# A change to a kernel

A Trainium2 kernel in raw Bass. Each change is traced through the code before it is run; then its result is given, and at the end why.

## The inputs

From the reference program:

~~~python
kernel_name = 'mk_gnn_ffn_d2_gnn_r8_8fb75c'
~~~

The reference program's inputs, by name, type and shape:

~~~text
x: float32 [1250, 512]
src: int32 [20000]
dst: int32 [20000]
edge_weight: float32 [20000]
L0_gnn_eps: float32 []
L0_gnn_W1: float32 [512, 1024]
L0_gnn_b1: float32 [1024]
L0_gnn_g1: float32 [1024]
L0_gnn_be1: float32 [1024]
L0_gnn_W2: float32 [1024, 512]
L0_gnn_b2: float32 [512]
L0_gnn_g2: float32 [512]
L0_gnn_be2: float32 [512]
L0_ffn_gate_w: float32 [1, 512, 8]
L0_ffn_experts: float32 [8, 512, 512]
L1_gnn_weight: float32 [512, 512]
L1_ffn_rw: float32 [7, 512]
L1_ffn_rb: float32 [7]
L1_ffn_w1: float32 [8, 512, 2048]
L1_ffn_b1: float32 [8, 2048]
L1_ffn_w2: float32 [8, 2048, 512]
L1_ffn_b2: float32 [8, 512]
~~~

## The kernel

This version passes the check below. Parts that the changes do not touch are left out, as marked.

~~~python
from contextlib import ExitStack
import numpy as np
import concourse.bass as bass
from concourse import mybir
F32 = mybir.dt.float32
F32R = mybir.dt.float32r
F16 = mybir.dt.float16
BF16 = mybir.dt.bfloat16
I32 = mybir.dt.int32
ACT = mybir.ActivationFunctionType
ALU = mybir.AluOpType
X = mybir.AxisListType.X
N = 1250
D = 512
TR = 125
NT = N // TR
EVEN_ROWS = 112
KD = D // 128
# ... lines 19 to 23 left out
SET = 3
# ... lines 25 to 39 left out
PLACES = 160
NP = NE * PLACES
CH = PLACES // 2
NG = NP // 128
# ... lines 44 to 66 left out
def shape_constants():
    c = np.zeros((128, C_END), np.float32)
# ... lines 69 to 92 left out
    digits = np.zeros((128, DG_END), np.float32)
    tried = np.zeros((128, len(SHIFTS) + 1), np.float32)
    for r, s in enumerate(SHIFTS):
# ... lines 96 to 132 left out
    def wait(self, n=None):
        self.engine.wait_ge(self.semaphore, self.n if n is None else n)
    def then(self, ins):
        n = self.mark(ins)
        self.wait()
        return n
# ... lines 139 to 143 left out
def phase_adjacency(nc, sem, g):
    RING = 3
# ... lines 146 to 165 left out
    E = room("column_onehot", [EB, RING, SET_PAIRS, COLUMNS], F32)
    L = room("low_onehot", [EB, RING, SET_PAIRS, 128], F32)
    LW = room("low_weighted", [EB, RING, SET_PAIRS, 128], F32)
# ... lines 169 to 194 left out
    var = sem("a_var")
    dev = sem("a_dev")
# ... lines 197 to 223 left out
    def bank(n, which):
        return g.psum[:, 2 * (n % RING) + which, 0:SET * COLUMNS]
    def piece(n, which, j):
        return g.psum[:, 2 * (n % RING) + which, j * COLUMNS:(j + 1) * COLUMNS]
# ... lines 228 to 235 left out
    with nc.Block() as block:
        @block.sync
        def _(sp):
# ... lines 239 to 246 left out
            for i in range(0, NT, 2):
                sp.dma_start(g.x_rows[0:EVEN_ROWS, i:i + 2, :], x_tiles[0:EVEN_ROWS, i:i + 2, :]).then_inc(g.x_loaded, 16)
            sp.dma_start(g.x_rows[EVEN_ROWS:TR, :, :], x_tiles[EVEN_ROWS:TR, :, :]).then_inc(g.x_loaded, 16)
        @block.vector
        def _(v):
            s = g.steps.on(v)
            s.mark(v.memset(g.zeros[:, :], 0.0))
# ... lines 254 to 256 left out
            s.then(v.tensor_scalar(win_i[:, :], raw_i[:, 1, :], float(WIN_MUL), 0.0, ALU.mult, ALU.add))
# ... lines 258 to 262 left out
            for a in range(4):
                at.spread = s.mark(v.tensor_scalar(spread[:, a, :], g.ones[0:EQ, 0:NW], extent[:, a:a + 1], None,
                                                   ALU.mult))
            v.wait_ge(src_loaded, 16)
            s.then(v.tensor_scalar(scaled_i[:, :], raw_i[:, 0, :], float(SRC_MUL), float(16 << SRC_SHIFT),
                                   ALU.mult, ALU.add))
            s.then(v.tensor_single_scalar(high_i[:, :], scaled_i[:, :], SRC_SHIFT, ALU.logical_shift_right))
            s.mark(v.scalar_tensor_tensor(out=keylow[:, 1, :], in0=high_i[:, :], scalar=-float(TR),
                                          in1=raw_i[:, 0, :], op0=ALU.mult, op1=ALU.add))
            s.then(v.scalar_tensor_tensor(out=part_key[:, :], in0=win_i[:, :], scalar=float(KEY - WIN),
                                          in1=raw_i[:, 1, :], op0=ALU.mult, op1=ALU.add))
            at.keyed = s.mark(v.scalar_tensor_tensor(out=keylow[:, 0, :], in0=high_i[:, :], scalar=float(WIN),
                                                     in1=part_key[:, :], op0=ALU.mult, op1=ALU.add))
# ... lines 276 to 279 left out
            s.then(v.scalar_tensor_tensor(out=meets[:, :], in0=ext[:, 1], scalar=g.rowno[0:NW, :],
                                          in1=meets1[:, :], op0=ALU.is_ge, op1=ALU.mult))
            s.mark(v.scalar_tensor_tensor(out=pick[:, 0, :], in0=meets[:, :], scalar=-256.0,
                                          in1=g.blkno[0:NW, :], op0=ALU.mult, op1=ALU.add))
            s.then(v.tensor_tensor(pick[:, 1, :], meets[:, :], g.blkno[0:NW, :], ALU.mult))
# ... lines 285 to 288 left out
            at.diag = s.mark(v.tensor_scalar(diag[:, :], g.ident[0:NW, 0:NW], lohi[:, 0:1], None, ALU.mult))
# ... lines 290 to 293 left out
            at.chosen = s.mark(v.tensor_tensor(
                chosen[:, :, :, :].rearrange("q h u w -> q (h u) w"),
                g.psum[0:EQ, 2, 0:NW].unsqueeze(1).to_broadcast(shape),
                g.slot_at[0:EQ, :].unsqueeze(2).to_broadcast(shape), ALU.is_equal))
# ... lines 298 to 303 left out
            first = [v.alloc_register(f"v_first{j}") for j in range(SET)]
# ... lines 305 to 311 left out
            for n in range(NSETS):
                pairs = pairs_of(n)
                windows = slice(n * SET, n * SET + pairs // SLOTS)
                if n == 0:
                    v.wait_ge(pair_copied, LOW_COPIED)
                if n >= RING:
                    v.wait_ge(used, n - RING + 1)
                shape = [EB, pairs, 128]
                v.tensor_tensor(L[:, n % RING, 0:pairs], g.lows[0:EB, :].unsqueeze(1).to_broadcast(shape),
                                g.pair_low[:, windows, :].rearrange("p w u -> p (w u)").unsqueeze(2).to_broadcast(shape),
                                ALU.is_equal).then_inc(low_made, 1)
                if n == 0:
                    v.wait_ge(turned, KEY_PICKED)
                    s.then(v.tensor_tensor(g.pair_key[:, :, :].rearrange("p w u -> p u w"),
                                           picked(PICK_KEY).rearrange("p (u w) -> p u w", u=SLOTS),
                                           g.w2k[0:EB, :].unsqueeze(1).to_broadcast([EB, SLOTS, NW]), ALU.subtract))
# ... lines 328 to 330 left out
                v.tensor_tensor(E[:, n % RING, 0:pairs], g.columns[0:EB, :].unsqueeze(1).to_broadcast(shape),
                                g.pair_key[:, windows, :].rearrange("p w u -> p (w u)").unsqueeze(2).to_broadcast(shape),
                                ALU.is_equal).then_inc(column_made, 1)
                v.reg_mov(need, m)
                with v.Fori(0, extra[n % LOAD]) as k:
                    lo = load_first(v, first, n)
# ... lines 337 to 351 left out
                if n in TILE_SET:
# ... lines 353 to 355 left out
                    v.bn_stats(g.stats[:, i, :], g.x_rows[:, i, :]).then_inc(stat, 1)
                if n == DEV_SET - 1:
                    s.mark(v.tensor_scalar(g.eps0[:, :], g.eps0[:, :], 1.0, None, ALU.add))
                    v.wait_ge(stat, NT)
                    for t in range(NT):
                        v.bn_aggr(g.meanvar[:, t, :], g.stats[:, t, :]).then_inc(var, 1)
            v.wait_ge(dev, 1)
            s.then(v.reciprocal(g.rstd[:, :], g.dev[:, :]))
            s.then(v.scalar_tensor_tensor(out=g.shift[:, :], in0=g.meanvar[:, :, 0], scalar=-1.0, in1=g.rstd[:, :],
                                          op0=ALU.mult, op1=ALU.mult))
# ... lines 366 to 368 left out
        def _(t):
            t.sem_inc(more_used, 2)
            t.sem_inc(drained, 2 * RING)
# ... lines 372 to 378 left out
            rows = [keylow[:, 0, :], keylow[:, 1, :], wraw[:, :]]
            for a, of in enumerate(rows):
# ... lines 381 to 392 left out
            for to, of in ((PICK_LOW, rows[1]), (PICK_KEY, rows[0]), (PICK_WEIGHT, rows[2])):
# ... lines 394 to 401 left out
            for n in range(NSETS):
# ... lines 403 to 409 left out
                if n in TILE_SET:
# ... lines 411 to 419 left out
                    for k in range(KD):
                        ins = t.transpose(g.psum[:, 6, k * TR:(k + 1) * TR], g.x_rows[:, i, k * 128:(k + 1) * 128],
# ... lines 422 to 433 left out
                for q in range(pairs):
                    t.matmul(piece(n, 0, q // SLOTS), ones_of(L[:, n % RING, q, :]), ones_of(E[:, n % RING, q, :]),
                             start=q == 0, stop=False, skip_group_check=True)
                by_scalar = (SET_PAIRS - HERE) * n
                for q in range(pairs):
# ... lines 439 to 442 left out
                    ins = t.matmul(piece(n, 1, q // SLOTS), LW[:, n % RING, q, :], E[:, n % RING, q, :],
# ... lines 444 to 455 left out
                for which in range(2):
                    ins = t.matmul(bank(n, which)[:, 0:128], g.zeros[0:EB, :], g.zeros[0:EB, :], start=False, stop=True,
# ... lines 458 to 460 left out
        def _(q):
            q.wait_ge(pair_copied, WEIGHT_COPIED)
            for n in range(NSETS):
                pairs = pairs_of(n)
                q.wait_ge(low_made, n + 1)
                if n >= RING:
                    q.wait_ge(used, n - RING + 1)
                for p in range(pairs - HERE, pairs):
                    w, u = n * SET + p // SLOTS, p % SLOTS
                    q.tensor_scalar(LW[:, n % RING, p, :], L[:, n % RING, p, :], g.pair_w[:, w, u:u + 1], None,
                                    ALU.mult).then_inc(weighted_here, 1)
        @block.scalar
        def _(a):
            def drain(n):
                a.wait_ge(summed, n + 1)
                windows = pairs_of(n) // SLOTS
                columns = slice(n * SET * WIN, (n * SET + windows) * WIN)
# ... lines 478 to 490 left out
            first = [a.alloc_register(f"a_first{j}") for j in range(SET)]
            m = a.alloc_register("more_weighted_blocks")
            a.reg_mov(m, 1)
            for n in range(NSETS):
# ... lines 495 to 498 left out
                if n >= RING:
                    a.wait_ge(used, n - RING + 1)
                for q in range(pairs - HERE):
                    w, u = n * SET + q // SLOTS, q % SLOTS
                    a.activation(LW[:, n % RING, q, :], L[:, n % RING, q, :], ACT.Copy,
                                 scale=g.pair_w[:, w, u:u + 1]).then_inc(weighted, 1)
                with a.Fori(0, extra[n % LOAD]) as k:
                    lo = load_first(a, first, n)
# ... lines 507 to 516 left out
                    a.wait_ge(x_gated, i)
                    a.activation(xT[:, :, :], g.psum[:, 6, 0:KD * TR].rearrange("p (k c) -> p k c", k=KD),
                                 ACT.Copy).then_inc(x_copied, 1)
                if n == DEV_SET:
                    a.wait_ge(var, NT)
                    a.activation(g.dev[:, :], g.meanvar[:, :, 1], ACT.Sqrt, bias=g.eps_col[0:TR, :]).then_inc(dev, 1)
                if n >= 1:
                    drain(n - 1)
            drain(NSETS - 1)
class NormSteps:
    LAG = 2
# ... lines 528 to 547 stand in the diff
        self.base = -NT
    def next_rows(self):
        self.base += NT
        return self
    def after(self, t):
        return self.base + t + 1
def deviation(a, g, sems, t):
    a.wait_ge(sems.var, sems.after(t))
    a.activation(g.dev[:, t:t + 1], g.meanvar[:, t, 1:2], ACT.Sqrt, bias=g.eps_col[0:TR, :]).then_inc(sems.dev, 1)
def norm_rows(a, g, to, t):
    return a.activation(to[:, t, :], g.x_rows[:, t, :], ACT.Identity, bias=g.shift[:, t:t + 1],
                        scale=g.rstd[:, t:t + 1])
def cut_products(t, out, stat, mov, start, stop, again=False):
    t.matmul(out, stat[0], mov[0], start=start, stop=False, skip_group_check=again)
    t.matmul(out, stat[0], mov[1], start=False, stop=False, skip_group_check=again)
    return t.matmul(out, stat[1], mov[0], start=False, stop=stop, skip_group_check=again)
def bn_scale_shift(v, s, g, var, dev, n, mean, var_ap, bias, gamma, beta, scale, shift, scratch):
    v.tensor_scalar(scratch[0], var_ap, EPS, None, ALU.add).then_inc(var, 1)
    s.then(v.tensor_tensor(scratch[1], mean, bias, ALU.add))
    s.then(v.tensor_tensor(scratch[1], bias, scratch[1], ALU.subtract))
    v.wait_ge(dev, n)
    s.then(v.reciprocal(scratch[3], scratch[2]))
    s.then(v.tensor_tensor(scale, scratch[3], gamma, ALU.mult))
    s.then(v.tensor_tensor(scratch[1], scratch[1], scale, ALU.mult))
def phase_gnn0(nc, sem, g):
# ... lines 573 to 576 left out
    R = g.rows_cut
# ... lines 578 to 591 left out
    r_hi = sem("g0_rhi")
    r_lo = sem("g0_rlo")
    residual = sem("g0_residual")
    scaled = sem("g0_scaled")
    normed = sem("g0_normed")
# ... lines 597 to 618 left out
    def r_at(k, part):
        return R[:, NT - 1 - k, part, :]
# ... lines 621 to 626 left out
    def W2_cut(k, part):
        return W2_first[:, k, part, :] if k < 2 else W2_rest[:, k - 2, part, :]
    with nc.Block() as block:
# ... lines 630 to 643 left out
        def _(q):
            for t in range(NT):
                q.wait_ge(normed, t + 1)
                q.tensor_tensor(g.x_rows[:, t, :], g.x_rows[:, t, :], g.xn[:, t, :], ALU.add).then_inc(residual, 1)
# ... lines 648 to 651 left out
            q.tensor_tensor(g.gate_part[:, :, :], by_tile, g.rstd[:, :].unsqueeze(2).to_broadcast(shape),
                            ALU.mult).then_inc(gate_step, 1)
            q.tensor_tensor(g.gate_base[:, :, :], g.shift[:, :].unsqueeze(2).to_broadcast(shape),
                            gate_sum.unsqueeze(1).to_broadcast(shape), ALU.mult).then_inc(gate_step, 1)
# ... lines 656 to 661 left out
        def _(a):
# ... lines 663 to 668 left out
            def drain1(m):
# ... lines 670 to 672 left out
                for b, (lo, hi) in enumerate(BLOCKS):
                    a.activation(g.h1[:, m, lo:hi], g.psum[:, bank1(m, b), 0:hi - lo], ACT.Relu,
                                 bias=bn.shift[:, m:m + 1], scale=bn.scale[:, m:m + 1]).then_inc(m1_drained, 1)
# ... lines 676 to 688 left out
            for i, (b, k) in enumerate(order0):
# ... lines 690 to 692 left out
                if b == 0:
                    norm_rows(a, g, g.xn, k).then_inc(normed, 1)
                    a.wait_ge(normed, k + 1)
                    a.activation(r_at(k, 0), g.xn[:, k, :], ACT.Identity).then_inc(r_hi, 1)
# ... lines 697 to 714 left out
        def _(t):
            for i, (b, k) in enumerate(order0):
# ... lines 717 to 719 left out
                if b == 0:
                    t.wait_ge(r_lo, k + 1)
                t.wait_ge(cut, i + 1)
                for d in range(KD):
                    ps = g.psum[:, bank0(b, d), 0:hi - lo]
                    f = slice(d * 128, (d + 1) * 128)
# ... lines 726 to 737 left out
            for m in range(KH0):
# ... lines 739 to 743 left out
                for b, (lo, hi) in enumerate(BLOCKS):
                    if m == 0 and b == 2:
                        t.wait_ge(lo_cut, 3 * KD)
                    for k in range(KD):
                        ins = cut_products(t, g.psum[:, bank1(m, b), 0:hi - lo],
# ... lines 749 to 751 left out
            for i, (b, k) in enumerate(order2):
# ... lines 753 to 761 left out
                for d in range(KD):
                    f = slice(d * 128, (d + 1) * 128)
                    ins = cut_products(t, g.psum[:, bank2(b, d), 0:hi - lo], (W2_cut(k, 0)[:, f], W2_cut(k, 1)[:, f]),
# ... lines 765 to 767 left out
                if k == KH0 - 1:
                    t.matmul(g.psum[:, bank2(b, 3), 0:2], g.zeros[:, :], g.zeros[:, 0:2], start=False,
                             stop=True, skip_group_check=True).then_inc(m2_summed, 1)
        @block.vector
        def _(v):
# ... lines 773 to 790 left out
            def norm1(m):
                v.wait_ge(m1_summed, m + 1)
                for b, (lo, hi) in enumerate(BLOCKS):
                    s.mark(v.bn_stats(bn.stats[:, b, :], g.psum[:, bank1(m, b), 0:hi - lo]))
                s.wait()
                s.then(v.bn_aggr(bn.mv[:, :], bn.stats[:, 0:3, :]))
                c = slice(m, m + 1)
# ... lines 798 to 800 left out
                v.tensor_tensor(bn.shift[:, c], bn.b[:, c], g.be1v[:, c], ALU.add).then_inc(m1_scaled, 1)
# ... lines 802 to 814 left out
            for t in range(NT):
                v.wait_ge(r_hi, t + 1)
                v.tensor_tensor(r_at(t, 1), g.xn[:, t, :], r_at(t, 0).bitcast(F32), ALU.subtract).then_inc(r_lo, 1)
            for t in range(NT):
                v.wait_ge(r_lo, t + 1)
                v.wait_ge(residual, t + 1)
                v.tensor_scalar(g.xn[:, t, :], g.xn[:, t, :], g.eps0[0:TR, :], None, ALU.mult).then_inc(scaled, 1)
# ... lines 822 to 838 left out
            for b, (lo, hi) in enumerate(BLOCKS):
                for d in range(KD):
                    v.wait_ge(m2_drained, KD * b + d + 1)
                    s.mark(v.bn_stats(bn.stats[:, d * 3 + b, :], g.yT[:, d, lo:hi]))
            s.wait()
            for d in range(KD):
                s.mark(v.bn_aggr(bn.mv4[:, d, :], bn.stats[:, 3 * d:3 * d + 3, :]))
# ... lines 846 to 849 left out
            v.tensor_tensor(bn.shift[:, 0:KD], bn.b[:, 0:KD], g.be2v[:, :], ALU.add).then_inc(m2_scaled, 1)
# ... lines 851 to 856 left out
def project(g):
    def produce(t, i, out):
        c = slice(i * TR, (i + 1) * TR)
        for k in range(KD):
            ins = cut_products(t, out, (g.gthi[:, k, c], g.gtlo[:, k, c]),
# ... lines 862 to 880 left out
        ins = t.transpose(g.psum[0:TR, turn_bank(i) + 1, j * TR:(j + 1) * TR],
                          g.A1T[0:TR, r, (c0 + j) * TR:(c0 + j + 1) * TR], g.ident[0:TR, 0:TR])
# ... lines 883 to 892 left out
def phase_route(nc, sem, g, produce, rows):
# ... lines 894 to 933 left out
    added = sem("c_added")
    stats = g.norm.next_rows()
    normed = sem("c_normed")
# ... lines 937 to 959 left out
    with nc.Block() as block:
        @block.vector
        def _(v):
            s = g.steps.on(v)
            lo, hi = BLOCKS[0]
            for d in range(KD // 2, KD):
                at.scaled = s.mark(v.tensor_scalar(g.yT[:, d, lo:hi], g.yT[:, d, lo:hi], g.bn.scale[:, d:d + 1],
                                                   g.bn.shift[:, d:d + 1], ALU.mult, ALU.add))
# ... lines 968 to 971 left out
            norm = NormSteps(v, s, g, stats)
            for i in range(NT + NormSteps.LAG):
                if i < NT:
                    v.wait_ge(produced, i + 1)
                    v.tensor_tensor(g.x_rows[:, i, :], g.x_rows[:, i, :], g.psum[0:TR, i % 4, :],
                                    ALU.add).then_inc(added, 1)
                    v.wait_ge(added, i + 1)
# ... lines 979 to 983 left out
                norm.step(i)
            def cut_rest(e, i):
                half = slice(i % 2 * 256, (i % 2 + 1) * 256)
# ... lines 987 to 990 left out
            v.wait_ge(stats.ready, stats.after(NT - 1))
            s.wait()
            s.mark(v.tensor_tensor(gates[:, :, :], gates[:, :, :], g.rstd[:, :].unsqueeze(2).to_broadcast(shape),
                                   ALU.mult))
            s.then(v.tensor_tensor(gate_shift[:, :, :], g.shift[:, :].unsqueeze(2).to_broadcast(shape),
                                   g.x_gates[:, NT * NE:(NT + 1) * NE].unsqueeze(1).to_broadcast(shape), ALU.mult))
            s.then(v.tensor_tensor(gates[:, :, :], gates[:, :, :], gate_shift[:, :, :], ALU.add))
            s.then(v.tensor_scalar(plan[:, :, :], gates[:, :, :], FLOOR, None, ALU.max))
            for i in range(SINKHORN):
# ... lines 1000 to 1002 left out
                s.then(v.reciprocal(rcol[:, :], g.psum[0:TR, 6, 0:NE]))
                s.then(v.tensor_tensor(plan[:, :, :], plan[:, :, :], rcol[:, :].unsqueeze(1).to_broadcast([TR, NT, NE]),
                                       ALU.mult))
                s.then(v.tensor_reduce(rowsum[:, :], plan[:, :, :], X, ALU.add))
                s.then(v.reciprocal(rrow[:, :], rowsum[:, :]))
                s.then(v.tensor_tensor(plan[:, :, :], plan[:, :, :], rrow[:, :].unsqueeze(2).to_broadcast([TR, NT, NE]),
                                       ALU.mult))
            at.planned = s.mark(v.tensor_copy(P16[:, :, :, :], plan[:, :, :].unsqueeze(3).to_broadcast(
                [TR, NT, NE, 16])))
            v.wait_ge(moved, SINKHORN + 2)
            for r, shift in enumerate(SHIFTS):
# ... lines 1014 to 1024 left out
                v.tensor_scalar(enough[:, :], count[:, :], g.digits[:, DG_TOP + r:DG_TOP + r + 1], float(2**shift),
                                ALU.is_ge, ALU.mult).then_inc(to_count, 1)
# ... lines 1027 to 1030 left out
            at.threshold = s.mark(v.tensor_scalar(diag[:, :], g.first16[:, :], bits[:, :].bitcast(F32), None, ALU.mult))
            v.wait_ge(back, 1)
            least = g.psum[0:TR, 7, 0:NE].unsqueeze(2).to_broadcast([TR, NE, NT])
# ... lines 1034 to 1038 left out
            def running():
                s.then(v.tensor_tensor_scan(flat(rank[:, :, :]), g.not_first_tile[0:TR, :],
                                            g.psum[0:TR, 6, 0:NE * NT], 0.0, ALU.mult, ALU.add))
# ... lines 1042 to 1044 left out
            s.then(v.tensor_scalar(need[:, :], need[:, :], -1.0, float(TOP), ALU.mult, ALU.add))
            s.then(v.tensor_tensor(rank[:, :, :], rank[:, :, :], need[:, :].unsqueeze(2).to_broadcast([TR, NE, NT]),
                                   ALU.is_le))
            s.then(v.tensor_tensor(rank[:, :, :], rank[:, :, :], equal[:, :, :], ALU.mult))
            s.then(v.tensor_tensor(chosen[:, :, :], above[:, :, :], rank[:, :, :], ALU.add))
            at.active = s.mark(v.scalar_tensor_tensor(out=active[:, :, :], in0=by_expert, scalar=0.5,
                                                      in1=chosen[:, :, :], op0=ALU.is_gt, op1=ALU.mult))
            s.then(v.tensor_reduce(is_out[:, :], chosen[:, :, :].rearrange("p e t -> p t e"), X, ALU.add))
            s.then(v.tensor_scalar(is_out[:, :], is_out[:, :], 1.0, None, ALU.add))
            s.then(v.reciprocal(is_out[:, :], is_out[:, :]))
            v.wait_ge(back, 3)
            running()
            s.then(v.tensor_tensor(rank[:, :, :], rank[:, :, :],
                                   g.place0[0:TR, :].unsqueeze(2).to_broadcast([TR, NE, NT]), ALU.add))
            s.then(v.tensor_tensor(rank[:, :, :], rank[:, :, :], active[:, :, :], ALU.mult))
# ... lines 1060 to 1066 left out
            s.then(v.tensor_tensor(hot_group[:, :, :], digits[:, 1, :].unsqueeze(2).to_broadcast([TR, NT, NG]),
                                   tables16[0:TR, C_G - C_Q:C_TOKEN - C_Q].unsqueeze(1).to_broadcast([TR, NT, NG]),
                                   ALU.is_equal))
            numbers = tables[0:TR, C_TOKEN - C_Q:].rearrange("p (t a) -> p t a", a=2)
            s.mark(v.tensor_tensor(token_part[:, :, :, :], hot_group[:, :, :].unsqueeze(3).to_broadcast([TR, NT, NG, 2]),
                                   numbers.unsqueeze(2).to_broadcast([TR, NT, NG, 2]), ALU.mult))
            at.hot = s.mark(v.tensor_tensor(hot_place[:, :, :], digits[:, 0, :].unsqueeze(2).to_broadcast([TR, NT, 128]),
                                            tables16[0:TR, 0:128].unsqueeze(1).to_broadcast([TR, NT, 128]),
                                            ALU.is_equal))
            s.mark(v.scalar_tensor_tensor(out=g.share[:, :], in0=place[:, :], scalar=1.0, in1=is_out[:, :],
                                          op0=ALU.min, op1=ALU.mult))
# ... lines 1078 to 1082 left out
        def _(t):
# ... lines 1084 to 1096 left out
            for i in range(NT):
# ... lines 1098 to 1102 left out
                if i >= 4:
                    t.wait_ge(added, i - 3)
# ... lines 1105 to 1111 left out
            t.wait_ge(added, NT)
# ... lines 1113 to 1157 left out
        def _(a):
            def apply(b, d):
                lo, hi = BLOCKS[b]
                a.activation(g.yT[:, d, lo:hi], g.yT[:, d, lo:hi], ACT.Relu, bias=g.bn.shift[:, d:d + 1],
# ... lines 1162 to 1169 left out
            for i in range(NT + 2):
                j = i - 2
                if i < NT:
                    deviation(a, g, stats, i)
# ... lines 1174 to 1176 left out
                if 0 <= j < NT:
                    a.wait_ge(stats.ready, stats.after(j))
                    norm_rows(a, g, rows, j).then_inc(normed, 1)
# ... lines 1180 to 1193 left out
        def _(sp):
            for e in range(2):
                sp.dma_start(g.eraw[:, e], g.experts[e].rearrange("(k p) d -> p k d", p=128)).then_inc(
                    g.w_loaded[e], 16)
            sp.dma_start(tables[:, :], g.consts_d[:, C_Q:C_END]).then_inc(tables_in, 16)
            for t in range(NT):
                sp.wait_ge(normed, t + 1)
                sp.dma_start(g.c_d[t * TR:(t + 1) * TR, :], g.c_rows[:, t, :]).then_inc(g.c_stored, 16)
            for e in range(2):
                sp.wait_ge(w_lo, len(SHIFTS) * (e + 1))
                sp.dma_start(g.eraw[:, e], g.experts[e + 2].rearrange("(k p) d -> p k d", p=128)).then_inc(
# ... lines 1205 to 1210 stand in the diff
        self.lo_cut = sem("g1_lo")
        self.used = sem("g1_used")
# ... lines 1213 to 1219 stand in the diff
        if i >= self.RING:
            a.wait_ge(self.used, i - self.RING + 1)
        a.activation(g.a1hi[:, i % self.RING, 0:hi - lo], g.A1T[0:TR, k, lo:hi], ACT.Copy).then_inc(self.hi_cut, 1)
    def scalar_drain(self, a, b):
        g, (lo, hi) = self.g, BLOCKS[b]
        a.wait_ge(self.summed, b + 1)
# ... lines 1226 to 1234 stand in the diff
        g, (b, k) = self.g, self.order[i]
        lo, hi = BLOCKS[b]
        v.wait_ge(self.hi_cut, i + 1)
        v.tensor_tensor(g.a1lo[:, i % self.RING, 0:hi - lo], g.A1T[0:TR, k, lo:hi],
                        g.a1hi[:, i % self.RING, 0:hi - lo].bitcast(F32), ALU.subtract).then_inc(self.lo_cut, 1)
    def vector_drain(self, v, b):
        g, (lo, hi) = self.g, BLOCKS[b]
        for d in range(KD):
            v.wait_ge(self.t_hi, b * KD + d + 1)
# ... lines 1244 to 1268 stand in the diff
                         stop=True, skip_group_check=True).then_inc(self.summed, 1)
def phase_experts(nc, sem, g):
    turned = sem("x_turned")
    x_hi = sem("x_hi")
    x_lo = sem("x_lo")
    w_hi = sem("x_whi")
    w_lo = sem("x_wlo")
# ... lines 1276 to 1282 stand in the diff
    normed = sem("x_normed")
    r_hi = sem("x_rhi")
    r_lo = sem("x_rlo")
    w2_in = sem("x_w")
    wt = sem("x_wt")
    wt_hi = sem("x_wt_hi")
    wt_lo = sem("x_wt_lo")
    gather = Gather1(sem, g)
    def arrival(i):
        return i if i < 2 else 1 + i // 2
    def cut_buffers(e):
        return (g.ewhi0, g.ewlo0) if e % 2 == 0 else (g.ewhi1, g.ewlo1)
    with nc.Block() as block:
        @block.gpsimd
        def _(q):
            q.wait_ge(g.c_stored, 16 * NT)
            for i in range(NG):
                q.indirect_dma_start(g.g_rows[:, i, :], None, g.c_d[:, :],
                                     bass.IndirectOffsetOnAxis(ap=g.token_of[:, i:i + 1], axis=0),
                                     bounds_check=N - 1, oob_is_err=False).then_inc(back[arrival(i)], 16)
            for i in range(4):
                q.wait_ge(stored[i], 16 * 4)
            q.wait_ge(x_lo, NG)
# ... lines 1306 to 1312 stand in the diff
                if c % 2 == 0 and 4 <= c // 2 + 3 < NE:
                    e = c // 2 + 3
                    sp.wait_ge(w_lo, e - 3)
                    sp.dma_start(g.eraw[:, e % 2], g.experts[e].rearrange("(k p) d -> p k d", p=128)).then_inc(
                        g.w_loaded[e % 2], 16)
                if c == NG:
                    sp.wait_ge(x_lo, NG)
                    sp.dma_start(g.W_rows[:, :, :], g.gnn1_weight.rearrange("(o p) d -> p o d", p=128)).then_inc(w2_in, 16)
                sp.wait_ge(copied, c + 1)
                sp.dma_start(g.results_d[c * CH:(c + 1) * CH, :], g.y_rows[:, c % 4, :]).then_inc(stored[c % 4], 16)
        @block.scalar
        def _(a):
# ... lines 1325 to 1334 left out
            for e in range(NE):
                if 1 <= e < NE - 1:
                    cut_w(e + 1)
                for h in range(2):
                    c = 2 * e + h
                    a.wait_ge(summed, c + 1)
                    if c >= 4:
                        a.wait_ge(stored[c % 4], 16 * (c // 4))
                    a.activation(g.y_rows[:, c % 4, :], g.psum[0:CH, 4 + c % 4, :], ACT.Copy).then_inc(copied, 1)
                    if c + 2 < NG:
                        cut_x(c + 2)
# ... lines 1346 to 1358 stand in the diff
        @block.vector
        def _(v):
            def cut_w(e):
                hi, lo = cut_buffers(e)
                v.wait_ge(w_hi, e - 1)
                v.tensor_tensor(lo[:, :, :], g.eraw[:, e % 2], hi[:, :, :].bitcast(F32),
                                ALU.subtract).then_inc(w_lo, 1)
            s = g.steps.on(v)
            def cut_x(i):
                v.wait_ge(x_hi, i + 1)
                c = slice(i * 128, (i + 1) * 128)
                v.tensor_tensor(g.gxlo[:, :, c], g.psum[:, i % 4, :].rearrange("p (k c) -> p k c", k=KD),
                                g.gxhi[:, :, c].bitcast(F32), ALU.subtract).then_inc(x_lo, 1)
            cut_x(0)
            cut_x(1)
            for e in range(NE):
                if 1 <= e < NE - 1:
                    cut_w(e + 1)
                for i in (2 * e + 2, 2 * e + 3):
                    if i < NG:
                        cut_x(i)
            for k in range(KD):
                v.wait_ge(wt_hi, k + 1)
# ... lines 1382 to 1400 stand in the diff
            def turn_x(i):
                t.wait_ge(back[arrival(i)], 16 if i < 2 else 32)
                if i >= 4:
                    t.wait_ge(x_lo, i - 3)
                for k in range(KD):
                    ins = t.transpose(g.psum[:, i % 4, k * 128:(k + 1) * 128],
                                      g.g_rows[:, i, k * 128:(k + 1) * 128], g.ident[:, :])
                ins.then_inc(turned, 1)
            turn_x(0)
            turn_x(1)
            for e in range(NE):
# ... lines 1412 to 1414 left out
                for h in range(2):
# ... lines 1416 to 1420 left out
                    at = slice(c * CH, (c + 1) * CH)
                    for k in range(KD):
                        ins = cut_products(t, g.psum[0:CH, 4 + c % 4, :], (g.gxhi[:, k, at], g.gxlo[:, k, at]),
                                           (hi[:, k, :], lo[:, k, :]), k == 0, k == KD - 1)
                    ins.then_inc(summed, 1)
                    if c + 2 < NG:
                        turn_x(c + 2)
            t.wait_ge(w2_in, 16)
            for k in range(KD):
                for o in range(KD):
                    ins = t.transpose(g.psum[:, k, o * 128:(o + 1) * 128],
                                      g.W_rows[:, o, k * 128:(k + 1) * 128], g.ident[:, :])
# ... lines 1433 to 1439 stand in the diff
FORMS = 20
WFORMS = 18
def tree_buffers(nc, g, low, middle, high):
    room = Room(nc, low)
    xf_at = room.next
    g.xf = room("f_xT", [128, KD, NPAD], F32)
    over = Room(nc, xf_at)
    g.w2hi = over("w2_hi", [128, 2, 2, D], F32R)
    g.w2lo = over("w2_lo", [128, 2, 2, D], F32R)
    g.b2b = over("b2_by_token", [128, 2, D], F32)
    room.next = max(room.next, over.next)
# ... lines 1451 to 1458 left out
        hi = room(f"w1_forms_hi{n}", [128, WFORMS, 128], F32R)
        at = room.next
        lo = room(f"w1_forms_lo{n}", [128, WFORMS, 128], F32R)
# ... lines 1462 to 1484 left out
def counts(names):
    return {name: i + 1 for i, name in enumerate(names.split())}
def phase_tree(nc, sem, g, produce, rows):
    LAG = 3
# ... lines 1489 to 1494 left out
    added = sem("f_added")
    stats = g.norm.next_rows()
    normed = sem("f_normed")
# ... lines 1498 to 1537 left out
    FORM_AT = {form: i for i, form in enumerate(FORM_ORDER)}
    SUMS = counts("A B F8 E F16 F F1 F5 H I F6 C F11 F7 F18 G F15 F10 F3 F14 F9 F13 F17 F4 F19 F2 F12")
    PART_AT = {name: 2 + i for i, name in enumerate("HICGEFAB")}
# ... lines 1541 to 1570 left out
    def tile_blocks(i):
        return [b for b, (lo, hi) in enumerate(TBLOCKS) if lo < (i + 1) * TR and hi > i * TR]
# ... lines 1573 to 1580 left out
    def store_out(eng, i):
        eng.wait_ge(y_added, y_count(LASTQ, i))
        for lo, hi in ((0, EVEN_ROWS), (EVEN_ROWS, TR)):
            eng.dma_start(g.out[i * TR + lo:i * TR + hi, :], g.x_rows[lo:hi, i, :]).then_inc(out_stored, 16)
# ... lines 1585 to 1591 left out
    def part(name):
# ... lines 1593 to 1596 left out
    with nc.Block() as block:
# ... lines 1598 to 1633 left out
        def _(q):
# ... lines 1635 to 1670 left out
            q.tensor_tensor(g.pairs[:, :, :].rearrange("p t (n b) -> p t n b", n=2),
                            g.branch[:, :, :, 0:1].to_broadcast([TR, NT, 2, 2]), by_node[:, :, 1:3, :],
                            ALU.mult).then_inc(leaf_step, 1)
            q.wait_ge(leaf_step, 1)
            q.tensor_tensor(g.leaf[:, :, :].rearrange("p t (n b) -> p t n b", n=4),
                            g.pairs[:, :, :].unsqueeze(3).to_broadcast([TR, NT, 4, 2]), by_node[:, :, 3:7, :],
                            ALU.mult).then_inc(leaf_made, 1)
# ... lines 1678 to 1680 left out
        def _(a):
            def form_highs(p, *after):
                for name in after:
# ... lines 1684 to 1702 left out
            for i in range(NT + 3):
                j = i - 2
                if 0 <= j < NT:
                    a.wait_ge(stats.ready, stats.after(j))
                    norm_rows(a, g, rows, j).then_inc(normed, 1)
# ... lines 1708 to 1713 left out
                if i < NT:
                    deviation(a, g, stats, i)
# ... lines 1716 to 1821 left out
        def _(t):
            def turn(i):
                t.wait_ge(normed, i + 1)
                if i >= 3:
                    t.wait_ge(moved, i - 2)
                for k in range(KD):
                    ins = t.transpose(g.psum[:, turned_bank(i), k * TR:(k + 1) * TR],
                                      rows[:, i, k * 128:(k + 1) * 128], g.ident[0:TR, 0:TR])
# ... lines 1830 to 1844 left out
            def multiply(G, bank, form, start=False):
# ... lines 1846 to 1848 left out
                return cut_products(t, g.psum[:, bank, 0:TBW], (g.whi[G % 2][:, w, :], g.wlo[G % 2][:, w, :]),
                                    (form_high(at, at + 1)[:, 0, :], g.xlo[:, at, :]), start, True, again=not start)
            def second(Q, i, ms):
                at = slice(i * TR, (i + 1) * TR)
                for m in ms:
# ... lines 1854 to 1862 left out
                    ins = cut_products(t, g.psum[0:TR, i % Y_BANKS, :], (hhi[:, m, at], hlo[:, m, at]),
# ... lines 1864 to 1924 left out
            for i in range(NT):
                if i >= 4:
                    t.wait_ge(added, i - 3)
                produce(t, i, g.psum[0:TR, i % 4, :]).then_inc(produced, 1)
                if i >= LAG:
                    turn(i - LAG)
# ... lines 1931 to 1941 left out
            t.wait_ge(added, 8)
            plain(0, 1)
            turn(9)
            t.wait_ge(added, NT)
# ... lines 1946 to 1971 left out
        def _(v):
# ... lines 1973 to 2040 left out
            def add_b2(Q):
                e = Q // 4
                if Q == 0:
                    v.wait_ge(leaf_made, 1)
                    v.wait_ge(normed, NT)
                if Q % 4 == 0:
                    v.wait_ge(b2_in, 16 * (e + 1))
                for i in B2_TILES[Q % 4]:
# ... lines 2049 to 2052 left out
                    v.scalar_tensor_tensor(out=g.x_rows[:, i, :], in0=g.b2b[0:TR, e % 2, :],
                                           scalar=g.leaf[:, i, e:e + 1], in1=g.x_rows[:, i, :],
                                           op0=ALU.mult, op1=ALU.add).then_inc(b2_added, 1)
            def add_y(Q, i):
# ... lines 2057 to 2062 left out
                v.scalar_tensor_tensor(out=g.x_rows[:, i, :], in0=g.psum[0:TR, i % Y_BANKS, :],
                                       scalar=g.leaf[:, i, e:e + 1], in1=g.x_rows[:, i, :],
                                       op0=ALU.mult, op1=ALU.add).then_inc(y_added, 1)
# ... lines 2066 to 2072 left out
            def less_both(to, a, b):
                v.scalar_tensor_tensor(out=to, in0=a, scalar=-1.0, in1=b, op0=ALU.mult,
# ... lines 2075 to 2082 left out
            norm = NormSteps(v, s, g, stats)
            v.memset(g.xf[:, :, N:NPAD], 0.0).then_inc(x_pad, 1)
            for i in range(NT + LAG):
                if i < NT:
                    v.wait_ge(produced, i + 1)
                    v.tensor_tensor(g.x_rows[:, i, :], g.x_rows[:, i, :], g.psum[0:TR, i % 4, :],
                                    ALU.add).then_inc(added, 1)
                    v.wait_ge(added, i + 1)
                norm.step(i)
                if i == 5:
                    w_rest(1)
                if i == 10:
                    v.wait_ge(moved, 7)
                    less_both(part("A"), x_block(3, 2), x_block(3, 1))
                if i == 11:
                    v.wait_ge(x_sum, SUMS["A"])
                    total(part("B"), part("A"), ALU.subtract, x_block(2, 2))
                    total(form_sum(8), x_block(2, 2), ALU.add, x_block(3, 2))
                    total(part("E"), part("A"), ALU.add, x_block(1, 2))
            v.wait_ge(x_sum, SUMS["E"])
            less_both(form_sum(16), x_block(1, 1), part("E"))
            total(part("F"), part("B"), ALU.subtract, x_block(2, 1))
# ... lines 2105 to 2110 left out
            total(part("H"), form_sum(5), ALU.subtract, part("A"))
            v.wait_ge(x_sum, SUMS["H"])
            total(part("I"), part("H"), ALU.add, x_block(0, 1))
            v.wait_ge(x_sum, SUMS["I"])
            total(form_sum(6), x_block(0, 2), ALU.add, part("I"))
            total(part("C"), x_block(1, 1), ALU.subtract, form_sum(1))
            v.wait_ge(x_sum, SUMS["C"])
            total(form_sum(11), part("B"), ALU.add, part("C"))
            total(form_sum(7), part("F"), ALU.subtract, x_block(2, 0))
            v.wait_ge(x_sum, SUMS["F7"])
            total(form_sum(18), part("A"), ALU.subtract, form_sum(7))
            total(part("G"), form_sum(5), ALU.subtract, x_block(0, 0))
            v.wait_ge(x_sum, SUMS["G"])
            total(form_sum(15), x_block(3, 0), ALU.subtract, part("G"))
# ... lines 2125 to 2134 left out
            total(form_sum(17), part("A"), ALU.subtract, form_sum(3))
            total(form_sum(4), x_block(3, 2), ALU.subtract, form_sum(9))
            total(form_sum(19), form_sum(1), ALU.subtract, part("F"))
# ... lines 2138 to 2222 left out
def gnn_ffn_kernel(nc, x, src, dst, edge_weight, gnn0_eps, gnn0_W1, gnn0_b1, gnn0_g1, gnn0_be1, gnn0_W2,
                   gnn0_b2, gnn0_g2, gnn0_be2, gate_w, experts, gnn1_weight, rw, rb, w1, b1, w2, b2,
                   consts_d, bits_d, out):
    with ExitStack() as ctx:
        def sem(name):
            return ctx.enter_context(nc.semaphore(name))
# ... lines 2229 to 2235 left out
        g.psum = ctx.enter_context(nc.psum_tensor("psum", [128, 8, 512], F32))
        g.x_loaded, g.W2_loaded = sem("x_loaded"), sem("W2_loaded")
        g.steps = Steps(sem("vector_steps"))
        g.norm = NormSems(sem)
# ... lines 2240 to 2261 left out
        g.zeros = keep("zeros", [128, 128], BF16)
# ... lines 2263 to 2266 left out
        g.share = keep("share", [TR, NT], F32)
        g.token_of = keep("token_of_place", [128, NG], I32)
        g.place_from = keep("place_from", [TR, NT], I32)
        g.stats = keep("stats", [TR, NT, 6], F32)
        g.meanvar = keep("meanvar", [TR, NT, 2], F32)
        g.dev = keep("dev", [TR, NT], F32)
        g.shift = keep("norm_shift", [TR, NT], F32)
        g.eps_col = keep("eps_col", [128, 1], F32)
        g.rstd = keep("rstd", [TR, NT], F32)
        bn = g.bn = Record()
        bn.stats = keep("bn_stats", [128, 12, 6], F32)
# ... lines 2278 to 2284 left out
        bn.shift = keep("bn_shift", [128, KH0], F32)
        g.route_small = keep.next
        assert keep.next + 32 * 20 <= X_AT, keep.next
        g.x_rows = Room(nc, X_AT)("x_rows", [TR, NT, D], F32)
# ... lines 2289 to 2305 left out
        g.rows_cut = room("xn_hi_lo", [TR, NT, 2, D], F32R)
# ... lines 2307 to 2329 left out
        g.gxhi = room("xT_by_place_hi", [128, KD, NP], F32R)
        g.gxlo = room("xT_by_place_lo", [128, KD, NP], F32R)
# ... lines 2332 to 2335 left out
        g.fetched_rows = Room(nc, fetched_at)("fetched_rows", [TR, NT, D], F32)
        g.c_d = nc.dram_tensor("c_rows_d", (N, D), F32).ap()
        g.results_d = nc.dram_tensor("expert_results_d", (NP, D), F32).ap()
# ... lines 2339 to 2342 left out
        g.xn1 = Room(nc, room.next)("d_rows", [TR, NT, D], F32)
# ... lines 2344 to 2350 left out
        g.r1hi = room("d_rows_hi", [TR, NT, D], F32R)
        f_rows_at = room.next - ROWS
        g.r1lo = room("d_rows_lo", [TR, NT, D], F32R)
        g.a1hi = room("A1_hi", [TR, 3, BW], F32R)
        g.a1lo = room("A1_lo", [TR, 3, BW], F32R)
# ... lines 2356 to 2385 left out
~~~

## The check

Each version is built for the chip and then run in the instruction-level simulator with its race detector on. The run must end, and the outputs must be finite and agree with the reference within bounds. A version can fail by a data race, a semaphore race, a deadlock, NaN or inf, wrong values, a read of memory that it has not written, or a refusal by the build. The simulator fills memory that was never written with NaN and refuses most reads of bytes that still belong to an earlier tile.

## Change 1, to the kernel above

~~~diff
--- before.py
+++ after.py
@@ -528,20 +528,27 @@
     def __init__(self, v, s, g, sems):
         self.v, self.s, self.g, self.sems = v, s, g, sems
         self.stat = {}
-    def step(self, i):
+    def alone(self, i):
+        v, s, g = self.v, self.s, self.g
+        s.then(v.bn_stats(g.stats[:, i, :], g.x_rows[:, i, :]))
+        v.bn_aggr(g.meanvar[:, i, :], g.stats[:, i, :]).then_inc(self.sems.var, 1)
+        self.finish(i)
+    def finish(self, t):
+        v, g = self.v, self.g
+        v.wait_ge(self.sems.dev, self.sems.after(t))
+        v.reciprocal(g.rstd[:, t:t + 1], g.dev[:, t:t + 1]).then_inc(self.sems.inverse, 1)
+        v.wait_ge(self.sems.inverse, self.sems.after(t))
+        v.scalar_tensor_tensor(out=g.shift[:, t:t + 1], in0=g.meanvar[:, t, 0:1], scalar=-1.0,
+                               in1=g.rstd[:, t:t + 1], op0=ALU.mult, op1=ALU.mult).then_inc(self.sems.ready, 1)
+    def step(self, i, first=0):
         v, s, g = self.v, self.s, self.g
         if i < NT:
             self.stat[i] = s.mark(v.bn_stats(g.stats[:, i, :], g.x_rows[:, i, :]))
-        if 0 <= i - 1 < NT:
+        if first <= i - 1 < NT:
             s.wait(self.stat[i - 1])
             v.bn_aggr(g.meanvar[:, i - 1, :], g.stats[:, i - 1, :]).then_inc(self.sems.var, 1)
-        if 0 <= i - self.LAG < NT:
-            t = i - self.LAG
-            v.wait_ge(self.sems.dev, self.sems.after(t))
-            v.reciprocal(g.rstd[:, t:t + 1], g.dev[:, t:t + 1]).then_inc(self.sems.inverse, 1)
-            v.wait_ge(self.sems.inverse, self.sems.after(t))
-            v.scalar_tensor_tensor(out=g.shift[:, t:t + 1], in0=g.meanvar[:, t, 0:1], scalar=-1.0,
-                                   in1=g.rstd[:, t:t + 1], op0=ALU.mult, op1=ALU.mult).then_inc(self.sems.ready, 1)
+        if first <= i - self.LAG < NT:
+            self.finish(i - self.LAG)
 class NormSems:
     def __init__(self, sem):
         self.var, self.dev, self.inverse, self.ready = (sem("norm_" + n) for n in ("var", "dev", "inverse", "ready"))
@@ -1205,6 +1212,7 @@
                     g.w_loaded[e], 16)
 class Gather1:
     RING = 3
+    EARLY = 3
     def __init__(self, sem, g):
         self.g = g
         self.hi_cut = sem("g1_hi")
@@ -1213,7 +1221,10 @@
         self.summed = sem("g1_summed")
         self.t_hi = sem("g1_thi")
         self.t_lo = sem("g1_tlo")
-        self.order = [(b, k) for b in range(3) for k in range(NT)]
+        both = [(b, k) for k in range(NT - 2) for b in range(2)]
+        self.order = both + [(b, k) for b in range(2) for k in (NT - 2, NT - 1)] + [(2, k) for k in range(NT)]
+    def chunks_behind(self, k):
+        return range(2 * k + 1, 2 * k + 3) if k >= 1 else ()
     def scalar_chunk(self, a, i):
         g, (b, k) = self.g, self.order[i]
         lo, hi = BLOCKS[b]
@@ -1226,9 +1237,10 @@
         for d in range(KD):
             a.activation(g.gthi[:, d, lo:hi], g.psum[:, b % 2 * 4 + d, 0:hi - lo], ACT.Copy).then_inc(self.t_hi, 1)
     def scalar_rest(self, a):
-        for i in range(NT, 3 * NT):
-            if i % NT == 2:
-                self.scalar_drain(a, i // NT - 1)
+        self.scalar_drain(a, 0)
+        for i in range(2 * NT + 1, 3 * NT):
+            if i == 2 * NT + 2:
+                self.scalar_drain(a, 1)
             self.scalar_chunk(a, i)
         self.scalar_drain(a, 2)
     def vector_chunk(self, v, i):
@@ -1244,25 +1256,37 @@
             v.tensor_tensor(g.gtlo[:, d, lo:hi], g.psum[:, b % 2 * 4 + d, 0:hi - lo],
                             g.gthi[:, d, lo:hi].bitcast(F32), ALU.subtract).then_inc(self.t_lo, 1)
     def vector_rest(self, v):
-        for i in range(NT, 3 * NT):
-            if i % NT == 3:
-                self.vector_drain(v, i // NT - 1)
+        self.vector_drain(v, 0)
+        for i in range(2 * NT + 1, 3 * NT):
+            if i == 2 * NT + 2:
+                self.vector_drain(v, 1)
             self.vector_chunk(v, i)
         self.vector_drain(v, 2)
-    def tensor(self, t, rows_cut):
+    def tensor(self, t, rows_hi, rows_lo):
         g = self.g
         for i, (b, k) in enumerate(self.order):
             lo, hi = BLOCKS[b]
-            if b == 0:
-                t.wait_ge(rows_cut, k + 1)
-            if k == 0 and b == 2:
+            moving = (g.a1hi[:, i % self.RING, 0:hi - lo], g.a1lo[:, i % self.RING, 0:hi - lo])
+            def out(d):
+                return g.psum[:, b % 2 * 4 + d, 0:hi - lo]
+            def rows(part, d):
+                return part[:, k, d * 128:(d + 1) * 128]
+            if b == 2 and k == 0:
                 t.wait_ge(self.t_lo, KD)
             t.wait_ge(self.lo_cut, i + 1)
-            for d in range(KD):
-                f = slice(d * 128, (d + 1) * 128)
-                ins = cut_products(t, g.psum[:, b % 2 * 4 + d, 0:hi - lo], (g.r1hi[:, k, f], g.r1lo[:, k, f]),
-                                   (g.a1hi[:, i % self.RING, 0:hi - lo], g.a1lo[:, i % self.RING, 0:hi - lo]),
-                                   k == 0, k == NT - 1)
+            if i == 0:
+                t.wait_ge(rows_hi, 1)
+                for d in range(KD):
+                    t.matmul(out(d), rows(g.r1hi, d), moving[0], start=True, stop=False)
+                    t.matmul(out(d), rows(g.r1hi, d), moving[1], start=False, stop=False)
+                t.wait_ge(rows_lo, 1)
+                for d in range(KD):
+                    ins = t.matmul(out(d), rows(g.r1lo, d), moving[0], start=False, stop=False)
+            else:
+                if b == 0:
+                    t.wait_ge(rows_lo, k + 1)
+                for d in range(KD):
+                    ins = cut_products(t, out(d), (rows(g.r1hi, d), rows(g.r1lo, d)), moving, k == 0, k == NT - 1)
             ins.then_inc(self.used, 1)
             if k == NT - 1:
                 t.matmul(g.psum[:, b % 2 * 4 + 3, 0:2], g.zeros[:, :], g.zeros[:, 0:2], start=False,
@@ -1276,7 +1300,11 @@
     summed = sem("x_summed")
     copied = sem("x_copied")
     stored = [sem("x_stored0"), sem("x_stored1"), sem("x_stored2"), sem("x_stored3")]
-    fetched = [sem(f"x_fetched{i}") for i in range(NT // 2)]
+    FETCHES = ((0,), (1,), (2, 3), (4, 5), (6, 7), (8, 9))
+    DIRECT = 2
+    IDLE = 32
+    fetched = [sem(f"x_fetched{i}") for i in range(len(FETCHES))]
+    fetch_of = {t: i for i, tiles in enumerate(FETCHES) for t in tiles}
     back = [sem(f"x_back{i}") for i in range(NG // 2 + 1)]
     added = sem("x_added")
     stats = g.norm.next_rows()
@@ -1306,7 +1334,7 @@
             for t in range(NT):
                 q.indirect_dma_start(g.fetched_rows[:, t, :], None, g.results_d[:, :],
                                      bass.IndirectOffsetOnAxis(ap=g.place_from[:, t:t + 1], axis=0),
-                                     bounds_check=NP - 1, oob_is_err=False).then_inc(fetched[t // 2], 16)
+                                     bounds_check=NP - 1, oob_is_err=False).then_inc(fetched[fetch_of[t]], 16)
         @block.sync
         def _(sp):
             for c in range(2 * NE):
@@ -1346,13 +1374,22 @@
             for k in range(KD):
                 a.wait_ge(wt, k + 1)
                 a.activation(g.WThi[:, k, :], g.psum[:, k, :], ACT.Copy).then_inc(wt_hi, 1)
-            for t in range(NT + 2):
-                if t >= 2:
+            for i in range(4):
+                a.wait_ge(stored[i], 16 * 4)
+            for i in range(gather.EARLY):
+                gather.scalar_chunk(a, i)
+            for t in range(DIRECT):
+                deviation(a, g, stats, t)
+                a.wait_ge(stats.ready, stats.after(t))
+                norm_rows(a, g, g.r1hi, t).then_inc(r_hi, 1)
+            for t in range(DIRECT, NT + 2):
+                if t >= DIRECT + 2:
                     a.wait_ge(stats.ready, stats.after(t - 2))
                     norm_rows(a, g, g.xn1, t - 2).then_inc(normed, 1)
-                    a.wait_ge(normed, t - 1)
+                    a.wait_ge(normed, t - 2 - DIRECT + 1)
                     a.activation(g.r1hi[:, t - 2, :], g.xn1[:, t - 2, :], ACT.Copy).then_inc(r_hi, 1)
-                    gather.scalar_chunk(a, t - 2)
+                for i in gather.chunks_behind(t - 2):
+                    gather.scalar_chunk(a, i)
                 if t < NT:
                     deviation(a, g, stats, t)
             gather.scalar_rest(a)
@@ -1382,19 +1419,33 @@
                 v.tensor_tensor(g.WTlo[:, k, :], g.psum[:, k, :], g.WThi[:, k, :].bitcast(F32),
                                 ALU.subtract).then_inc(wt_lo, 1)
             norm = NormSteps(v, s, g, stats)
-            for t in range(NT + 3):
+            def add_fetched(t):
+                v.wait_ge(fetched[fetch_of[t]], 16 * len(FETCHES[fetch_of[t]]))
+                v.scalar_tensor_tensor(out=g.x_rows[:, t, :], in0=g.fetched_rows[:, t, :],
+                                       scalar=g.share[:, t:t + 1], in1=g.x_rows[:, t, :],
+                                       op0=ALU.mult, op1=ALU.add).then_inc(added, 1)
+                v.wait_ge(added, t + 1)
+            def rows_lo(t):
+                v.wait_ge(r_hi, t + 1)
+                v.tensor_tensor(g.r1lo[:, t, :], g.xn1[:, t, :], g.r1hi[:, t, :].bitcast(F32),
+                                ALU.subtract).then_inc(r_lo, 1)
+            for i in range(gather.EARLY):
+                gather.vector_chunk(v, i)
+            for t in range(DIRECT):
+                add_fetched(t)
+                norm.alone(t)
+                v.wait_ge(stats.ready, stats.after(t))
+                s.then(v.tensor_scalar(g.xn1[:, t, :], g.x_rows[:, t, :], g.rstd[:, t:t + 1], g.shift[:, t:t + 1],
+                                       ALU.mult, ALU.add))
+                rows_lo(t)
+            for t in range(DIRECT, NT + 3):
                 if t < NT:
-                    v.wait_ge(fetched[t // 2], 32)
-                    v.scalar_tensor_tensor(out=g.x_rows[:, t, :], in0=g.fetched_rows[:, t, :],
-                                           scalar=g.share[:, t:t + 1], in1=g.x_rows[:, t, :],
-                                           op0=ALU.mult, op1=ALU.add).then_inc(added, 1)
-                    v.wait_ge(added, t + 1)
-                norm.step(t)
-                if t >= 3:
-                    v.wait_ge(r_hi, t - 2)
-                    v.tensor_tensor(g.r1lo[:, t - 3, :], g.xn1[:, t - 3, :], g.r1hi[:, t - 3, :].bitcast(F32),
-                                    ALU.subtract).then_inc(r_lo, 1)
-                    gather.vector_chunk(v, t - 3)
+                    add_fetched(t)
+                norm.step(t, DIRECT)
+                if t - 3 >= DIRECT:
+                    rows_lo(t - 3)
+                for i in gather.chunks_behind(t - 3):
+                    gather.vector_chunk(v, i)
             gather.vector_rest(v)
         @block.tensor
         def _(t):
@@ -1433,7 +1484,10 @@
                 ins.then_inc(wt, 1)
             t.wait_ge(wt_lo, KD)
             t.wait_ge(copied, 2 * NE)
-            gather.tensor(t, r_lo)
+            for i in range(IDLE):
+                t.matmul(g.psum[:, 4 + i % 4, :].rearrange("p (c d) -> p c d", c=4), g.zeros[:, :],
+                         g.zeros[:, :].unsqueeze(1).to_broadcast([128, 4, 128]), start=True, stop=True)
+            gather.tensor(t, r_hi, r_lo)
 PAIRS = HID1 // 256
 STEPS = 48
 NPAD = 3 * TBW
~~~

### Trace

1. Hunks, in order.
 - `NormSteps`: adds `alone` and `finish`; `step` gains `first`. Touches `stats`, `meanvar`, `rstd`, `shift` and the four norm semaphores.
 - `Gather1`: `EARLY = 3`, a new `order`, and `chunks_behind`; ring slots of `a1hi`/`a1lo`.
 - `scalar_rest`, `vector_rest`: start at chunk 21, drains moved.
 - `tensor`: waits on `rows_hi`/`rows_lo`; chunk 0 is split into two passes.
 - `phase_experts`: six `fetched` semaphores and their increment.
 - Scalar body: waits on `stored`, early chunks, tiles 0 and 1 written straight to `r1hi`.
 - Vector body: the same regrouping, with `xn1` of tiles 0 and 1 written here.
 - Tensor body: 32 idle matmuls into banks 4 to 7.

2. Norm counts. `alone(0)` and `alone(1)` give `var` base+1 and base+2. `step(2, 2)` only takes statistics, since 2 <= 1 is false. `step(3, 2)` aggregates tile 2 and `step(4, 2)` aggregates 3 and finishes 2. `step(10)` aggregates 9, `step(11)` finishes 9, and `step(12)` does nothing. Each semaphore therefore gets ten increments in tile order, matching `base + t + 1` and the next `next_rows()`. The other phases call `step(i)` with `first=0`, the old text.

3. Same-engine hazards in `alone`. The Trainium skill's VectorE page warns that a pipeline drain does not make a same-engine read-after-write safe. Here `bn_stats` goes through `s.then`, which waits. The read of `meanvar` in `finish` follows `wait_ge(dev)`, and the scalar raised `dev` only after `var`. `rstd` is read after `inverse`, and `shift` after the explicit `stats.ready` wait. The new `xn1` write uses `s.then` before `rows_lo` reads it. Every read has its wait.

4. Order of chunks, NT = 10. `both` is i = 2k+b for k 0..7, giving 0..15. Then 16=(0,8), 17=(0,9), 18=(1,8), 19=(1,9), and 20..29 are block 2. Early gives 0, 1, 2. `chunks_behind(1)` is 3, 4; `chunks_behind(5)` is 11, 12; `chunks_behind(9)` is 19, 20. The rest is 21..29. Scalar uses k = t-2 up to 9 at t = 11; vector uses k = t-3 up to 9 at t = 12. Both make every chunk once in index order, so `hi_cut` and `lo_cut` equal i+1.

5. Can the ring deadlock? Scalar chunk i waits `used >= i-2`.
 - First trips: chunks 3 and 4 need tensor chunks 0 and 1, which need `r_hi` 1, `r_lo` 1 and `lo_cut` 2. The vector raises these in its early and direct parts, before its loop.
 - The vector in its loop at t = 3 gives `var` for tile 2, and at t = 4 for tile 3 before `finish(2)`. `finish(2)` needs scalar `deviation(2)`, issued at scalar t = 2 before chunk 3. No cycle.
 - Middle: scalar t = 5 finishes rows 3, then chunks 7 and 8 need `used` 5 and 6. Tensor chunk 4=(0,2) needs `r_lo` 3, raised by vector t = 5 through `rows_lo(2)`, and that needs `r_hi` 3 from scalar t = 4. Vector t = 5 also needs dev of tile 3, from scalar t = 3.
 - Last: scalar t = 11 issues `r_hi` 10, then chunk 19 needs `used` 17, so (0,8) with `r_lo` 9. Chunk 20 needs `used` 18, so (0,9) with `r_lo` 10. Vector t = 12 runs `rows_lo(9)` before its chunk 19. It all advances.

6. Drains. Scalar `drain(0)` waits `summed` 1, raised after chunk 17, whose data is ready by then. Vector `drain(0)` raises `t_lo` to 4. Tensor chunk 20=(2,0) waits `t_lo` 4 and rewrites banks 0 to 3. Scalar chunk 21 needs `used` 19, tensor chunk 18, which needs no drain. `drain(1)` comes before chunk 22 and waits `summed` 2, after chunk 19. Block 1 lives in banks 4 to 7, so draining 0 to 3 while block 1 multiplies uses different banks. Between scalar and vector, `t_hi` orders each bank. No collision.

7. Does chunk 0's split break accumulation? For d = 0..3, `start=True` opens bank d, then two non-start matmuls follow after `rows_lo`. One group per bank, so the skill's PSUM rule that `first_mm` clears a whole bank over the written quadrants does no harm. Chunk 1 starts in banks 4 to 7 and chunk 20 in 0 to 3 (k = 0 in each). Sums remain hi·hi, hi·lo, lo·hi.

8. Row waits. For b = 1, chunk (1,k) always follows (0,k) on the queue, which waited `r_lo` k+1; that holds in the reordered tail 16..19 also. `r_lo` k+1 implies `r_hi` k+1 through the vector's own wait.

9. Ring overwrite: `a1hi` slot i is read by the vector and by tensor chunk i. The write of chunk i+3 waits `used` i+1, which follows `lo_cut` i+1. Both readers are done.

10. `fetched`: tiles 0 and 1 have their own semaphore, waited at 16; pairs are waited at 32, the full total. No partial count on a shared semaphore is trusted.

11. `normed` now counts only tiles 2..9. Its wait is `t - 2 - DIRECT + 1`: 1 at t = 4, 8 at t = 11. Correct. For these tiles the printed vector code reaches `xn1` behind `r_hi`.

12. Values for tiles 0 and 1: scalar writes rounded `r1hi`; vector writes `xn1` and subtracts. hi+lo represents `xn1` whatever the last-bit difference between the two engines. An Identity activation into an F32R buffer also appears at `r_at(k, 0)`.

13. Idle matmuls: bf16 zeros [128,128], moving [128,4,128] = 512 columns, output 512 fp32 = one bank. Banks 4 to 7 were last read by the scalar's `y_rows` copies, closed by `t.wait_ge(copied, 2 * NE)`. Each closes its group with `stop=True`, and block 1's start comes later on the same queue; the skill says matmuls complete in program order.

14. Early writes of `a1hi`/`a1lo` now precede any wait for a fetch. Could the bytes still be in use? Store DMAs reading `y_rows` are closed by four waits for `stored` at 64 (16 chunks, 4 each). Tensor readers of expert operands and `W_rows` precede `wt` 4, which scalar awaited. The remaining concern is `fetched_rows` overlapping these buffers: formerly tiles 0 to 3 had landed first. The addresses are in left-out lines, so nothing printed shows an overlap.

15. Weighing: counts, ring, banks and group flags all close. The riskiest new access is the early `a1hi` write, closed for the visible readers by `a.wait_ge(stored[i], 16 * 4)` and the earlier `wt` waits. A data race through an unseen overlay is the residual risk. The forecast is a pass.

Verdict before the run: it passes the check (chance of passing: 80 in 100).

### Result

The version passed the check. It also gave the right result on a Trainium2 chip.

## Why change 1 passed

A near version failed with a data race:

~~~text
RaceCondition: Single-core race (core 0)
WRITE(A1_lo_8295) without proper synchronization with prior op READ(A1_lo_8295) which is PE instruction #2111, but this WRITE is only synchronized with PE instructions through #2044.
Prior Instruction I-9257 :  PE Matmult out=[dt.float32@psum_set+1536:[[4096, 128], [1, 418]]] in=[dt.float32r@A1_lo_8295_set+836:[[1254, 125], [1, 418]], dt.float32r@d_rows_hi_8292_set+896:[[5120, 125], [1, 128]]] start_tensor_calc=False stop_tensor_calc=False tile_size=(128, 128) tile_position=(0, 0) 
[cut]
~~~

From that version to this one:

~~~diff
--- before.py
+++ after.py
@@ -1225,5 +1225,5 @@
         self.order = both + [(b, k) for b in range(2) for k in (NT - 2, NT - 1)] + [(2, k) for k in range(NT)]
     def chunks_behind(self, k):
-        return range(2 * k + 1, 2 * k + 3) if k else ()
+        return range(2 * k + 1, 2 * k + 3) if k >= 1 else ()
     def scalar_chunk(self, a, i):
         g, (b, k) = self.g, self.order[i]
~~~

The weakest place is the vector engine's first loop trip. `for t in range(DIRECT, NT + 3)` starts at t = 2 and calls `gather.chunks_behind(t - 3)`, so k = -1. In this version `if k >= 1 else ()` returns nothing.

The near version's `if k else ()` treats -1 as true and returns `range(-1, 1)`, chunks -1 and 0. Chunk -1 is `self.order[-1]`, (2, 9), in slot -1 % 3 = 2. Its wait, `v.wait_ge(self.hi_cut, i + 1)`, asks only for 0, and `vector_chunk` has no `used` wait of its own.

The message names a PE read of `A1_lo` at offset 836 = 2 x 418, slot 2. The stationary operand is `d_rows_hi` at 896 = 512 + 384, so k = 1 and d = 3, and the output is bank 3. That is chunk 2 = (0, 1), already released by `EARLY` and `r_lo` 2. The part of the message shown does not identify the write, but the two versions differ only for negative k, and of the two chunks that this adds only -1 lies in slot 2.

Normally the vector rewrites a slot only behind `hi_cut`, raised by a scalar chunk that waited for `used`. The deciding rule comes from the code: -1 is true in Python, and the ordering reaches the vector only through `hi_cut`. The message confirms the unordered pair. The scalar calls `chunks_behind(t - 2)` from k = 0, so it never meets -1.

The trace in hindsight. The forecast was right. Steps 4, 5 and 9 decided it: every chunk once in index order, no cycle, and slot reuse behind `used`.

Two steps have slips that do not change the verdict. Step 5 says that the vector raises `r_hi` 1, `r_lo` 1 and `lo_cut` 2, but `r_hi` is raised by the scalar, in `norm_rows(a, g, g.r1hi, t).then_inc(r_hi, 1)`. Step 7 puts both non-start matmuls of chunk 0 after `rows_lo`, but the one with `moving[1]` stands before `t.wait_ge(rows_lo, 1)` and only the `r1lo` one follows it. Step 4 gave the vector's index only "up to 9", and so passed over its lower end, k = -1 at t = 2, which `if k >= 1 else ()` closes; this was the riskiest call, and the last step did not name it. Step 9 quotes the `used` wait for `a1hi`; for `a1lo` the order passes through `hi_cut`, which it left unsaid.

Step 14 rested on left-out lines. The run settles its doubt about `fetched_rows` overlapping the early cuts, so far as the race detector sees.

To carry over. When a change has two engines call one index helper at different lags, evaluate it at each engine's first trip, negative indices included: a truthiness guard lets -1 through, and a semaphore wait computed from it may be met at once.
